# A change to a kernel

A Trainium2 kernel in Tile for eight cores. Each change is traced through the code before it is run; then its result is given, and at the end why.

## The inputs

From the reference program:

~~~python
kernel_name = 'mk_recurrent_d1_jaxref_r8_98e8c6'
~~~

The reference program's inputs, by name, type and shape, before any split over the cores:

~~~text
L0_attn_hidden_states: bfloat16 [8, 512, 128]
L0_attn_in_proj_w: bfloat16 [512, 128]
L0_attn_conv_w: bfloat16 [256, 32, 4]
L0_attn_conv_b: bfloat16 [256]
L0_attn_ln_g: bfloat16 [256]
L0_attn_ln_b: bfloat16 [256]
L0_attn_fc_w: bfloat16 [128, 256]
L0_attn_fc_b: bfloat16 [128]
L0_attn_cproj_w: bfloat16 [256, 128]
L0_attn_cproj_b: bfloat16 [256]
L0_attn_out_w: bfloat16 [128, 256]
L0_ffn_ln1_w: bfloat16 [128]
L0_ffn_ln1_b: bfloat16 [128]
L0_ffn_w_qkv: bfloat16 [128, 384]
L0_ffn_w_proj: bfloat16 [128, 128]
L0_ffn_ln2_w: bfloat16 [128]
L0_ffn_ln2_b: bfloat16 [128]
L0_ffn_gate_w: bfloat16 [128, 8]
L0_ffn_gate_b: bfloat16 [8]
L0_ffn_w1: bfloat16 [8, 128, 512]
L0_ffn_w2: bfloat16 [8, 512, 128]
~~~

## The kernel

This version passes the check below.

~~~python
import concourse.bass as bass
from concourse import mybir
F32 = mybir.dt.float32
BF = mybir.dt.bfloat16
I32 = mybir.dt.int32
AF = mybir.ActivationFunctionType
ALU = mybir.AluOpType
AX = mybir.AxisListType
ET = mybir.EngineType
EPS = 1e-5
SHIFT = 40.0
SCALE = 1.0 / (8.0 ** 0.5)
def input_shard_spec():
    return {"L0_attn_hidden_states": (("core_a", "core_b", "hbm"), None, None)}
def kernel(tc, ins, outs):
    nc = tc.nc
    out = outs[0]
    V, S, P, T = nc.vector, nc.scalar, nc.gpsimd, nc.tensor
    x_d = ins["L0_attn_hidden_states"]
    with tc.sbuf_pool(name="cst", bufs=1) as cst, tc.sbuf_pool(name="wk", bufs=2) as wk, \
         tc.sbuf_pool(name="pp", bufs=10) as pp, tc.psum_pool(name="ps", bufs=1) as ps:
        def sring(dt=F32):
            return ps.tile([128, 512], dt, name="sr", tag="sr", bufs=5)
        def misc(dt=F32):
            return ps.tile([128, 512], dt, name="ms", tag="ms", bufs=2)
        def cT(shape, dt, name):
            return cst.tile(shape, dt, name=name)
        region = tc.manual_schedule(engines={ET.PE, ET.Activation, ET.DVE, ET.Pool})
        region.__enter__()
        xt = cT([128, 4, 128], BF, "xt")
        nc.sync.dma_start(out=xt[:], in_=x_d[0].rearrange("(p t) d -> p t d", t=4))
        wqkv = cT([128, 384], BF, "wqkv")
        nc.scalar.dma_start(out=wqkv[:], in_=ins["L0_ffn_w_qkv"][:, :])
        rows1 = cT([2, 128], BF, "rows1")
        nc.sync.dma_start(out=rows1[0:1, :], in_=ins["L0_ffn_ln1_w"][:].unsqueeze(0))
        nc.sync.dma_start(out=rows1[1:2, :], in_=ins["L0_ffn_ln1_b"][:].unsqueeze(0))
        wprj_b = cT([128, 128], BF, "wprj_b")
        nc.sync.dma_start(out=wprj_b[:], in_=ins["L0_ffn_w_proj"][:, :])
        inw = cT([128, 4, 128], BF, "inw")
        nc.sync.dma_start(out=inw[:], in_=ins["L0_attn_in_proj_w"].rearrange("(c p) d -> p c d", p=128))
        rows = cT([11, 128], BF, "rows")
        for r, k in ((0, "L0_attn_ln_g"), (2, "L0_attn_ln_b"), (4, "L0_attn_conv_b"), (6, "L0_attn_cproj_b")):
            nc.sync.dma_start(out=rows[r:r + 2, :], in_=ins[k][:].rearrange("(c p) -> c p", c=2))
        nc.sync.dma_start(out=rows[8:9, :], in_=ins["L0_attn_fc_b"][:].unsqueeze(0))
        nc.sync.dma_start(out=rows[9:10, :], in_=ins["L0_ffn_ln2_w"][:].unsqueeze(0))
        nc.sync.dma_start(out=rows[10:11, :], in_=ins["L0_ffn_ln2_b"][:].unsqueeze(0))
        cvw = cT([128, 2, 32, 4], BF, "cvw")
        nc.sync.dma_start(out=cvw[:], in_=ins["L0_attn_conv_w"].rearrange("(c p) i k -> p c i k", p=128))
        gw_b = cT([128, 8], BF, "gw_b")
        nc.sync.dma_start(out=gw_b[:], in_=ins["L0_ffn_gate_w"][:, :])
        gb_b = cT([128, 8], BF, "gb_b")
        nc.sync.dma_start(out=gb_b[:], in_=ins["L0_ffn_gate_b"][:].partition_broadcast(128))
        l2w_b = cT([128, 128], BF, "l2w_b")
        nc.sync.dma_start(out=l2w_b[:], in_=ins["L0_ffn_ln2_w"][:].partition_broadcast(128))
        l2b_b = cT([128, 128], BF, "l2b_b")
        nc.sync.dma_start(out=l2b_b[:], in_=ins["L0_ffn_ln2_b"][:].partition_broadcast(128))
        fcw = cT([128, 256], BF, "fcw")
        nc.sync.dma_start(out=fcw[:], in_=ins["L0_attn_fc_w"][:, :])
        cpw = cT([128, 2, 128], BF, "cpw")
        nc.sync.dma_start(out=cpw[:], in_=ins["L0_attn_cproj_w"].rearrange("(c p) d -> p c d", p=128))
        ouw = cT([128, 256], BF, "ouw")
        nc.sync.dma_start(out=ouw[:], in_=ins["L0_attn_out_w"][:, :])
        w1 = cT([128, 8, 512], BF, "w1")
        nc.sync.dma_start(out=w1[:], in_=ins["L0_ffn_w1"].rearrange("e d h -> d e h"))
        w2 = cT([128, 4, 8, 128], BF, "w2")
        for i in range(4):
            nc.sync.dma_start(out=w2[:, i], in_=ins["L0_ffn_w2"][:, i * 128:(i + 1) * 128, :].rearrange("e p d -> p e d"))
        wz = cT([128, 512], BF, "wz")
        V.memset(wz[:], 0.0)
        sq0 = cT([128, 8], F32, "sq0")
        V.memset(sq0[:, 0:1], 1.0)
        S.activation(sq0[:, 1:2], sq0[:, 0:1], AF.Sqrt)
        pd = misc()
        for _ in range(13):
            T.matmul(pd[:], lhsT=wz[:, 0:128], rhs=wz[:], start=True, stop=True)
        io = cT([128, 128], I32, "io")
        P.iota(io[:], pattern=[[1, 128]], base=0, channel_multiplier=-1)
        pi = cT([128, 1], I32, "pi")
        P.iota(pi[:], pattern=[[1, 1]], base=0, channel_multiplier=1)
        rev = cT([128, 8], F32, "rev")
        P.iota(rev[:], pattern=[[-1, 8]], base=8, channel_multiplier=0, allow_small_or_imprecise_dtypes=True)
        vaug = cT([128, 4, 16, 32], F32, "vaug")
        P.memset(vaug[:], 1.0)
        cvA = cT([128, 2, 4, 128], BF, "cvA")
        idf = cT([128, 128], F32, "idf")
        V.tensor_scalar(idf[:], io[:], 0.0, None, op0=ALU.is_equal)
        idb = cT([128, 128], BF, "idb")
        V.tensor_copy(idb[:], idf[:])
        lq_i = cT([128, 1], I32, "lq_i")
        lk_i = cT([128, 1], I32, "lk_i")
        V.tensor_scalar(lq_i[:], pi[:], 3, 1, op0=ALU.logical_shift_right, op1=ALU.bitwise_and)
        V.tensor_scalar(lk_i[:], pi[:], 4, 1, op0=ALU.logical_shift_right, op1=ALU.bitwise_and)
        nlq = cT([128, 1], F32, "nlq")
        nlk = cT([128, 1], F32, "nlk")
        V.tensor_scalar(nlq[:], lq_i[:], -1.0, None, op0=ALU.mult)
        V.tensor_scalar(nlk[:], lk_i[:], -1.0, None, op0=ALU.mult)
        nsh = cT([128, 1], F32, "nsh")
        V.memset(nsh[:], -SHIFT)
        onb = cT([128, 128], BF, "onb")
        V.memset(onb[:], 1.0 / 256.0)
        on1 = cT([128, 128], BF, "on1")
        V.memset(on1[:], 1.0)
        st = cT([128, 4, 6], F32, "st")
        mv = cT([128, 4, 2], F32, "mv")
        for t in range(4):
            V.bn_stats(st[:, t], xt[:, t])
        for t in range(4):
            V.bn_aggr(mv[:, t], st[:, t])
        vv = cT([128, 2, 4], F32, "vv")
        V.tensor_scalar(vv[:, 0], mv[:, :, 1], 1.0 + EPS, EPS * EPS, op0=ALU.mult, op1=ALU.add)
        V.tensor_scalar(vv[:, 1], mv[:, :, 1], EPS, None, op0=ALU.add)
        sv = cT([128, 2, 4], F32, "sv")
        S.activation(sv[:], vv[:], AF.Sqrt)
        wqd = cT([128, 16, 4, 8], BF, "wqd")
        wkd = cT([128, 16, 4, 8], BF, "wkd")
        V.tensor_copy(wkd[:], wqkv[:, 128:256].rearrange("p (h i) -> p h i", i=8).unsqueeze(2).to_broadcast([128, 16, 4, 8]))
        rs = cT([128, 2, 4], F32, "rs")
        V.reciprocal(rs[:], sv[:])
        S.activation(sq0[:, 2:3], sq0[:, 0:1], AF.Exp)
        s1, r0 = rs[:, 0], rs[:, 1]
        xh = cT([128, 4, 128], F32, "xh")
        xn = cT([128, 4, 128], F32, "xn")
        xnb = cT([128, 4, 128], BF, "xnb")
        for t in range(4):
            V.tensor_scalar(xh[:, t], xt[:, t], mv[:, t, 0:1], s1[:, t:t + 1], op0=ALU.subtract, op1=ALU.mult)
        for t in range(4):
            P.tensor_scalar(xn[:, t], xt[:, t], mv[:, t, 0:1], r0[:, t:t + 1], op0=ALU.subtract, op1=ALU.mult)
        P.tensor_copy(xnb[:], xn[:])
        V.tensor_copy(wqd[:], wqkv[:, 0:128].rearrange("p (h i) -> p h i", i=8).unsqueeze(2).to_broadcast([128, 16, 4, 8]))
        pc = sring(BF)
        T.transpose(pc[:, 0:2], rows1[:], idb[0:2, 0:2])
        c1 = cT([128, 2], F32, "c1")
        V.tensor_copy(c1[:], pc[:, 0:2])
        t1f = cT([128, 512], F32, "t1f")
        t1h = cT([128, 512], BF, "t1h")
        t1l = cT([128, 512], BF, "t1l")
        for hf in range(2):
            pt = misc()
            for t in range(2):
                T.transpose(pt[:, t * 128:(t + 1) * 128], xh[:, 2 * hf + t], idf[:])
            hs_ = slice(256 * hf, 256 * hf + 256)
            S.activation(t1h[:, hs_], pt[:, 0:256], AF.Identity, bias=c1[:, 1:2], scale=c1[:, 0:1])
            V.tensor_scalar(t1f[:, hs_], pt[:, 0:256], c1[:, 0:1], c1[:, 1:2], op0=ALU.mult, op1=ALU.add)
            V.tensor_tensor(t1l[:, hs_], t1f[:, hs_], t1h[:, hs_], op=ALU.subtract)
        qT = cT([128, 4, 512], BF, "qT")
        kT = cT([128, 4, 512], BF, "kT")
        def qk_mm(g):
            r = []
            for w in (wkd, wqd):
                pq = sring() if g == 0 else misc()
                wg = w[:, 4 * g:4 * g + 4].rearrange("p h c i -> p (h c i)")
                T.matmul(pq[:], lhsT=wg, rhs=t1h[:], start=True, stop=False)
                T.matmul(pq[:], lhsT=wg, rhs=t1l[:], start=False, stop=True)
                r.append(pq)
            return r
        def qk_ev(g, r):
            for pq, dst, nl in ((r[0], kT, nlk), (r[1], qT, nlq)):
                hb = wk.tile([128, 512], BF, name="hb")
                S.activation(hb[:], pq[:], AF.Copy)
                V.scalar_tensor_tensor(dst[:, g], hb[:], nl[:], pq[:], op0=ALU.mult, op1=ALU.add)
        def s_quad(t, g):
            sp = [sring() for _ in range(4)]
            for kb in range(4):
                for j in range(4):
                    T.matmul(sp[j][:, kb * 128:(kb + 1) * 128],
                             lhsT=kT[32 * j:32 * j + 32, g, kb * 128:(kb + 1) * 128],
                             rhs=qT[32 * j:32 * j + 32, g, t * 128:(t + 1) * 128], start=True, stop=True)
            return sp
        def exps(sp):
            pe = []
            for j in range(4):
                p = pp.tile([128, 512], F32, name="pexp")
                S.activation(p[:], sp[j][:], AF.Exp, bias=nsh[:], scale=SCALE)
                pe.append(p)
            return pe
        def pvs(acc, g, pe):
            for kb in range(4):
                for j in range(4):
                    T.matmul(acc[32 * j:32 * j + 32, g], lhsT=vaug[:, kb, 4 * g + j, :],
                             rhs=pe[j][:, kb * 128:(kb + 1) * 128], start=kb == 0, stop=kb == 3,
                             tile_position=(0, 32 * j))
        gw = cT([128, 8], F32, "gw")
        gb = cT([128, 8], F32, "gb")
        wprj = cT([128, 128], F32, "wprj")
        l2w = cT([128, 128], F32, "l2w")
        l2b = cT([128, 128], F32, "l2b")
        cols = cT([128, 11], F32, "cols")
        sden = cT([128, 4, 16], F32, "sden")
        x1 = [cT([128, 128], F32, f"x1_{t}") for t in range(4)]
        oh = [cT([128, 8], F32, f"oh_{t}") for t in range(4)]
        xm = [cT([128, 8, 128], BF, f"xm_{t}") for t in range(4)]
        pre = [cT([128, 512], BF, f"pre_{t}") for t in range(4)]
        ost = cT([128, 4, 128], BF, "ost")
        sh = cT([128, 4, 128], F32, "sh")
        def newton1(var, nm, eps):
            v = wk.tile([128, 1], F32, name="nv" + nm)
            V.tensor_scalar(v[:], var, eps, None, op0=ALU.add)
            yi = wk.tile([128, 1], I32, name="ni" + nm)
            V.tensor_scalar(yi[:], v[:].bitcast(I32), 1, None, op0=ALU.logical_shift_right)
            y = wk.tile([128, 1], F32, name="ny" + nm)
            V.tensor_scalar(y[:].bitcast(I32), yi[:], -1.0, float(0x5F376908), op0=ALU.mult, op1=ALU.add)
            h = wk.tile([128, 1], F32, name="nh" + nm)
            V.tensor_scalar(h[:], v[:], -0.5, None, op0=ALU.mult)
            a = wk.tile([128, 1], F32, name="na" + nm)
            for c in (1.5008789, 1.5000006):
                V.scalar_tensor_tensor(a[:], y[:], h[:], y[:], op0=ALU.mult, op1=ALU.mult)
                V.scalar_tensor_tensor(y[:], a[:], c, y[:], op0=ALU.add, op1=ALU.mult)
            return y
        def chain(t, acc):
            yT = wk.tile([128, 4, 128], F32, name="yT")
            V.tensor_copy(yT[:], acc[:])
            yield
            py = misc()
            for g in range(4):
                T.transpose(py[:, g * 128:(g + 1) * 128], yT[:, g], idf[:])
            pyv = py[:].rearrange("p (h c) -> p h c", c=32)
            rc = wk.tile([128, 16], F32, name="rc")
            V.reciprocal(rc[:], pyv[:, :, 8])
            yn = wk.tile([128, 16, 8], F32, name="yn")
            V.tensor_tensor(yn[:], pyv[:, :, 0:8], rc[:].unsqueeze(2).to_broadcast([128, 16, 8]), op=ALU.mult)
            V.tensor_copy(sden[:, t], pyv[:, :, 8])
            yield
            pz = misc()
            T.transpose(pz[:, 0:128], yn[:].rearrange("p h i -> p (h i)"), idf[:])
            ynT = wk.tile([128, 128], F32, name="ynT")
            V.tensor_copy(ynT[:], pz[:, 0:128])
            yield
            po = misc()
            T.matmul(po[:, 0:128], lhsT=ynT[:], rhs=wprj[:], start=True, stop=True)
            V.tensor_tensor(x1[t][:], po[:, 0:128], xn[:, t], op=ALU.add)
            st2 = wk.tile([128, 6], F32, name="st2")
            V.bn_stats(st2[:], x1[t][:])
            mv2 = wk.tile([128, 2], F32, name="mv2")
            V.bn_aggr(mv2[:], st2[:])
            r2 = newton1(mv2[:, 1:2], "2", EPS)
            z = wk.tile([128, 128], F32, name="z")
            V.tensor_scalar(z[:], x1[t][:], mv2[:, 0:1], r2[:], op0=ALU.subtract, op1=ALU.mult)
            t2a = wk.tile([128, 128], F32, name="t2a")
            P.tensor_tensor(out=t2a[:], in0=z[:], in1=l2w[:], op=ALU.mult)
            t2b = wk.tile([128, 128], BF, name="t2b")
            P.tensor_tensor(out=t2b[:], in0=t2a[:], in1=l2b[:], op=ALU.add)
            yield
            yield
            pg = misc()
            T.transpose(pg[:, 0:128], z[:], idf[:])
            t2T = wk.tile([128, 128], F32, name="t2T")
            V.tensor_scalar(t2T[:], pg[:, 0:128], cols[:, 9:10], cols[:, 10:11], op0=ALU.mult, op1=ALU.add)
            yield
            pl = misc()
            T.matmul(pl[:, 0:8], lhsT=t2T[:], rhs=gw[:], start=True, stop=True)
            lg = wk.tile([128, 8], F32, name="lg")
            V.tensor_tensor(lg[:], pl[:, 0:8], gb[:], op=ALU.add)
            mx = wk.tile([128, 1], F32, name="mx")
            V.reduce_max(mx[:], lg[:], axis=AX.X)
            cand = wk.tile([128, 8], F32, name="cand")
            V.scalar_tensor_tensor(cand[:], lg[:], mx[:], rev[:], op0=ALU.is_equal, op1=ALU.mult)
            mx2 = wk.tile([128, 1], F32, name="mx2")
            V.reduce_max(mx2[:], cand[:], axis=AX.X)
            V.tensor_scalar(oh[t][:], cand[:], mx2[:], None, op0=ALU.is_equal)
            D = wk.tile([128, 8, 128], BF, name="D")
            for e in range(8):
                V.tensor_scalar(D[:, e], idb[:], oh[t][:, e:e + 1], None, op0=ALU.mult)
            yield
            yield
            for hf in range(2):
                px = misc()
                T.matmul(px[:], lhsT=t2b[:], rhs=D[:, 4 * hf:4 * hf + 4].rearrange("p e q -> p (e q)"), start=True, stop=True)
                if hf:
                    S.activation(xm[t][:, 4:8].rearrange("p e q -> p (e q)"), px[:], AF.Copy)
                else:
                    V.tensor_copy(xm[t][:, 0:4].rearrange("p e q -> p (e q)"), px[:])
                yield
        def moe_w1(t, fused):
            ph = misc()
            for i in range(4):
                for e in range(8):
                    T.matmul(ph[:, i * 128:(i + 1) * 128], lhsT=w1[:, e, i * 128:(i + 1) * 128], rhs=xm[t][:, e], start=e == 0, stop=e == 7)
                if i < 3:
                    yield
            if fused:
                S.activation(pre[t][:], ph[:], AF.Gelu_apprx_tanh)
            else:
                V.tensor_copy(pre[t][:], ph[:])
            yield
        def moe_gelu(t):
            S.activation(pre[t][:], pre[t][:], AF.Gelu_apprx_tanh)
        def moe_w2(t):
            sel = wk.tile([128, 8, 128], BF, name="sel")
            for hf in range(2):
                py = misc()
                for i in range(4):
                    T.matmul(py[:], lhsT=pre[t][:, i * 128:(i + 1) * 128], rhs=w2[:, i, 4 * hf:4 * hf + 4].rearrange("p e d -> p (e d)"), start=i == 0, stop=i == 3)
                if hf:
                    V.tensor_tensor(sel[:, 4:8], py[:].rearrange("p (e d) -> p e d", e=4),
                                    oh[t][:, 4:8].unsqueeze(2).to_broadcast([128, 4, 128]), op=ALU.mult)
                else:
                    for e in range(4):
                        S.activation(sel[:, e], py[:, e * 128:(e + 1) * 128], AF.Copy, scale=oh[t][:, e:e + 1])
                yield
            pf = misc()
            for e in range(8):
                T.matmul(pf[:, 0:128], lhsT=idb[:], rhs=sel[:, e], start=e == 0, stop=e == 7)
            f = wk.tile([128, 128], F32, name="f")
            V.tensor_tensor(f[:], pf[:, 0:128], x1[t][:], op=ALU.add)
            yield
            tf = wk.tile([128, 128], F32, name="tf")
            S.activation(tf[:], f[:], AF.Tanh, scale=0.5)
            fs = wk.tile([128, 128], F32, name="fs")
            P.tensor_tensor(out=fs[:], in0=f[:], in1=sh[:, t], op=ALU.mult)
            gg = wk.tile([128, 128], F32, name="gg")
            V.scalar_tensor_tensor(gg[:], tf[:], 1.0, fs[:], op0=ALU.add, op1=ALU.mult)
            V.tensor_tensor(ost[:, t], gg[:], xt[:, t], op=ALU.add)
            yield
        def sbranch():
            P.memset(cvA[:], 0.0)
            pT = misc(BF)
            T.transpose(pT[:, 0:11], rows[:], idb[0:11, 0:11])
            V.tensor_copy(cols[:], pT[:, 0:11])
            P.tensor_copy(wprj[:], wprj_b[:])
            P.tensor_copy(gw[:], gw_b[:])
            P.tensor_copy(gb[:], gb_b[:])
            P.tensor_copy(l2w[:], l2w_b[:])
            P.tensor_copy(l2b[:], l2b_b[:])
            yield
            pT = misc(BF)
            for c in range(4):
                T.transpose(pT[:, c * 128:(c + 1) * 128], inw[:, c], idb[:])
            inT = cT([128, 512], BF, "inT")
            V.tensor_copy(inT[:], pT[:])
            for c in range(2):
                for gg in range(4):
                    pr = slice(32 * gg, 32 * gg + 32)
                    P.tensor_copy(cvA[pr, c, :, 32 * gg:32 * gg + 32], cvw[pr, c].rearrange("p i k -> p k i"))
            yield
            pT = misc(BF)
            for t in range(4):
                T.transpose(pT[:, t * 128:(t + 1) * 128], xnb[:, t], idb[:])
            xnT = cT([128, 512], BF, "xnT")
            V.tensor_copy(xnT[:].rearrange("d (p t) -> d t p", t=4), pT[:].rearrange("d (t p) -> d t p", t=4))
            yield
            cvT = cT([128, 2, 4, 128], BF, "cvT")
            for c in range(2):
                pT = misc(BF)
                for k in range(4):
                    T.transpose(pT[:, k * 128:(k + 1) * 128], cvA[:, c, k], idb[:])
                V.tensor_copy(cvT[:, c].rearrange("p k o -> p (k o)"), pT[:])
                yield
            hT = cT([128, 2, 515], BF, "hT")
            P.memset(hT[:, :, 0:3], 0.0)
            g2 = cT([128, 2, 512], F32, "g2")
            for c in range(2):
                pm = misc()
                T.matmul(pm[:], lhsT=inT[:, c * 128:(c + 1) * 128], rhs=xnT[:], start=True, stop=True)
                V.tensor_copy(hT[:, c, 3:515], pm[:])
                yield
            for c in range(2):
                pm = misc()
                T.matmul(pm[:], lhsT=inT[:, 256 + c * 128:256 + (c + 1) * 128], rhs=xnT[:], start=True, stop=True)
                th = wk.tile([128, 512], F32, name="th")
                S.activation(th[:], pm[:], AF.Tanh, scale=0.5)
                V.scalar_tensor_tensor(g2[:, c], th[:], 1.0, pm[:], op0=ALU.add, op1=ALU.mult)
                yield
            pT = misc(BF)
            for c in range(2):
                T.transpose(pT[:, c * 128:(c + 1) * 128], fcw[:, c * 128:(c + 1) * 128], idb[:])
            for c in range(2):
                T.transpose(pT[:, 256 + c * 128:256 + (c + 1) * 128], ouw[:, c * 128:(c + 1) * 128], idb[:])
            fcT = cT([128, 4, 128], BF, "fcT")
            V.tensor_copy(fcT[:].rearrange("p c j -> p (c j)"), pT[:])
            ouT = fcT[:, 2:4]
            fcg = cT([128, 2, 128], BF, "fcg")
            for c in range(2):
                P.tensor_scalar(fcg[:, c], fcT[:, c], cols[:, c:c + 1], None, op0=ALU.mult)
            ouq = cT([128, 2, 128], BF, "ouq")
            P.tensor_scalar(ouq[:], ouT, 0.25, None, op0=ALU.mult)
            colb = cT([128, 2], BF, "colb")
            P.tensor_copy(colb[:], cols[:, 2:4])
            cpb2 = cT([128, 2], F32, "cpb2")
            P.tensor_scalar(cpb2[:], cols[:, 6:8], 2.0, None, op0=ALU.mult)
            yield
            h2 = cT([128, 2, 512], BF, "h2")
            hb2 = cT([128, 2, 512], BF, "hb2")
            for c in range(2):
                pm = misc()
                for k in range(4):
                    T.matmul(pm[:], lhsT=cvT[:, c, k], rhs=hT[:, c, k:k + 512], start=k == 0, stop=k == 3)
                V.scalar_tensor_tensor(h2[:, c], pm[:], cols[:, 4 + c:5 + c], g2[:, c], op0=ALU.add, op1=ALU.mult)
                P.tensor_scalar(hb2[:, c], h2[:, c], cpb2[:, c:c + 1], 1.0, op0=ALU.add, op1=ALU.mult)
                yield
            pm = misc()
            for c in range(2):
                T.matmul(pm[:, 0:128], lhsT=cpw[:, c], rhs=ouT[:, c], start=c == 0, stop=c == 1)
            for c in range(2):
                T.matmul(pm[:, 128:129], lhsT=fcT[:, c], rhs=colb[:, c:c + 1], start=c == 0, stop=c == 1)
            ocq = cT([128, 128], BF, "ocq")
            V.tensor_scalar(ocq[:], pm[:, 0:128], 0.25, None, op0=ALU.mult)
            fcb = cT([128, 1], F32, "fcb")
            V.tensor_tensor(fcb[:], pm[:, 128:129], cols[:, 8:9], op=ALU.add)
            fcbh = cT([128, 1], F32, "fcbh")
            V.tensor_scalar(fcbh[:], fcb[:], 0.5, None, op0=ALU.mult)
            yield
            pm = misc()
            for c in range(2):
                T.matmul(pm[:], lhsT=onb[:], rhs=h2[:, c], start=c == 0, stop=c == 1)
            hc = cT([128, 2, 512], BF, "hc")
            hs = cT([128, 2, 512], BF, "hs")
            for c in range(2):
                V.tensor_tensor(hc[:, c], h2[:, c], pm[:], op=ALU.subtract)
                P.tensor_tensor(out=hs[:, c], in0=hc[:, c], in1=hc[:, c], op=ALU.mult)
            yield
            yield
            yield
            pm = misc()
            for t in range(4):
                for c in range(2):
                    T.matmul(pm[:, t:t + 1], lhsT=hs[:, c, t * 128:(t + 1) * 128], rhs=onb[:, 0:1], start=c == 0, stop=c == 1)
            v = cT([128, 4], F32, "lv")
            V.tensor_scalar(v[:], pm[:, 0:4], 4 * EPS, None, op0=ALU.add)
            yi = cT([128, 4], I32, "li")
            V.tensor_scalar(yi[:], v[:].bitcast(I32), 1, None, op0=ALU.logical_shift_right)
            y = cT([128, 4], F32, "ly")
            V.tensor_scalar(y[:].bitcast(I32), yi[:], -1.0, float(0x5F376908), op0=ALU.mult, op1=ALU.add)
            a = cT([128, 4], F32, "la")
            for cc_ in (1.5008789, 1.5000006):
                V.tensor_tensor(a[:], y[:], y[:], op=ALU.mult)
                V.scalar_tensor_tensor(a[:], a[:], -0.5, v[:], op0=ALU.mult, op1=ALU.mult)
                V.scalar_tensor_tensor(y[:], a[:], cc_, y[:], op0=ALU.add, op1=ALU.mult)
            Dr = cT([128, 4, 128], BF, "Dr")
            for t in range(4):
                V.tensor_scalar(Dr[:, t], idb[:], y[:, t:t + 1], None, op0=ALU.mult)
            yield
            yield
            yield
            pm = misc()
            T.matmul(pm[:], lhsT=on1[:], rhs=Dr[:].rearrange("p t q -> p (t q)"), start=True, stop=True)
            rb = cT([128, 512], F32, "rb")
            S.activation(rb[:], pm[:], AF.Copy)
            yield
            pm = misc()
            for c in range(2):
                T.matmul(pm[:], lhsT=fcg[:, c], rhs=hc[:, c], start=c == 0, stop=c == 1)
            u = cT([128, 512], F32, "u")
            V.tensor_tensor(u[:], pm[:], rb[:], op=ALU.mult)
            th = wk.tile([128, 512], F32, name="th")
            S.activation(th[:], u[:], AF.Tanh, scale=0.5, bias=fcbh[:])
            ub = cT([128, 512], F32, "ub")
            P.tensor_scalar(ub[:], u[:], fcb[:], 1.0, op0=ALU.add, op1=ALU.mult)
            m2 = cT([128, 512], BF, "m2")
            V.scalar_tensor_tensor(m2[:], th[:], 1.0, ub[:], op0=ALU.add, op1=ALU.mult)
            yield
            yield
            yield
            pm = misc()
            tk = lambda a, t: a.rearrange("d (p t) -> d t p", t=4)[:, t]
            for t in range(4):
                tt = slice(t * 128, (t + 1) * 128)
                T.matmul(pm[:, tt], lhsT=tk(m2[:], t), rhs=ocq[:], start=True, stop=False)
                T.matmul(pm[:, tt], lhsT=tk(hb2[:, 0], t), rhs=ouq[:, 0], start=False, stop=False)
                T.matmul(pm[:, tt], lhsT=tk(hb2[:, 1], t), rhs=ouq[:, 1], start=False, stop=True)
            V.tensor_copy(sh[:].rearrange("p t d -> p (t d)"), pm[:])
            yield
        def step(g):
            return next(g, "end") != "end"
        fillers = []
        chains = []
        def pump():
            while chains:
                if step(chains[0]):
                    break
                chains.pop(0)
            while fillers:
                if step(fillers[0]):
                    break
                fillers.pop(0)
        r0_ = qk_mm(0)
        qk_ev(0, r0_)
        pv = misc()
        for t in range(4):
            T.matmul(pv[:, t * 128:(t + 1) * 128], lhsT=t1h[:, t * 128:(t + 1) * 128], rhs=wqkv[:, 256:384], start=True, stop=False)
            T.matmul(pv[:, t * 128:(t + 1) * 128], lhsT=t1l[:, t * 128:(t + 1) * 128], rhs=wqkv[:, 256:384], start=False, stop=True)
        sp = s_quad(0, 0)
        V.tensor_copy(vaug[:, :, :, 0:8], pv[:].rearrange("p (k h i) -> p k h i", k=4, i=8))
        qk_ev(1, qk_mm(1))
        fillers.append(sbranch())
        units = [(t, g) for t in range(4) for g in range(4)]
        acc = None
        for n, (t, g) in enumerate(units):
            if g == 0:
                acc = ps.tile([128, 4, 128], F32, name="acc", tag="acc", bufs=1)
            pe = exps(sp)
            if n + 1 < 16:
                sp = s_quad(*units[n + 1])
            if t == 0 and g < 2:
                qk_ev(g + 2, qk_mm(g + 2))
            if n > 1:
                pump()
            pvs(acc, g, pe)
            if n > 1:
                pump()
            if g == 3:
                chains.append(chain(t, acc))
                if t < 2:
                    fillers.append(moe_w1(t, False))
                if t < 3:
                    step(chains[0])
        def run(*gens):
            gens = list(gens)
            while gens:
                gens = [g for g in gens if step(g)]
        while fillers:
            pump()
        while len(chains) > 1:
            pump()
        def rest():
            yield from moe_w1(2, True)
            for t in range(2):
                moe_gelu(t)
            for t in range(3):
                yield from moe_w2(t)
        run(chains[0], rest())
        run(moe_w1(3, True))
        run(moe_w2(3))
        region.__exit__(None, None, None)
        every = cT([128, 8, 512], BF, "every")
        with tc.collective(replica_groups=[list(range(8))], shared_outs=[every[:]], sems=1) as cc:
            (recv,) = cc.sems
            cc.remote_dma_broadcast_einops(every[:], ost[:].rearrange("p t d -> p (t d)"), remote_sem=recv, repeat="R p f -> S p R f")
            cc.wait_inc(recv, 16, acquire=[every[:]])
        for b in range(8):
            (nc.sync if b % 2 else nc.scalar).dma_start(out=out[b].rearrange("(p t) d -> p t d", t=4), in_=every[:, b].rearrange("p (t d) -> p t d", t=4))
~~~

## The check

Each version is built for the chip and then run in the instruction-level simulator with its race detector on. The run must end, and the outputs must be finite and agree with the reference within bounds. A version can fail by a data race, a semaphore race, a deadlock, NaN or inf, wrong values, a read of memory that it has not written, or a refusal by the build. The simulator fills memory that was never written with NaN and refuses most reads of bytes that still belong to an earlier tile. Tile gives a tile its slot at its first write; tiles of one tag take their slots in the order in which the code first writes them, while other ready work may be reordered; a deadlock over slots is found when the kernel is built. The race detector takes semaphore waits and drains, with what follows from them, as order. Queue order serves between TensorE's matmuls and transposes, except in the row-tile case below; on another engine it does not order a compute instruction's write after an earlier compute instruction's read, whatever the distance. It also counts as data races, when nothing orders them, two engines on one PSUM bank and 32-partition quadrant, reads included; two matmuls from different row tiles of one tiling mode into one bank and quadrant; and two Pool instructions in which different Q7 cores both read or both write the same 16 partitions, the cores being counted from each operand's start partition. A wait on an engine's compute instruction covers its earlier compute instructions. Most reads of SBUF or PSUM bytes last written under another tensor's name are refused, padding included.

## Change 1, to the kernel above

~~~diff
--- before.py
+++ after.py
@@ -8,7 +8,7 @@
 AX = mybir.AxisListType
 ET = mybir.EngineType
 EPS = 1e-5
-SHIFT = 40.0
+SHIFT = 113.0
 SCALE = 1.0 / (8.0 ** 0.5)
 def input_shard_spec():
     return {"L0_attn_hidden_states": (("core_a", "core_b", "hbm"), None, None)}
@@ -70,7 +70,8 @@
         sq0 = cT([128, 8], F32, "sq0")
         V.memset(sq0[:, 0:1], 1.0)
         S.activation(sq0[:, 1:2], sq0[:, 0:1], AF.Sqrt)
-        pd = misc()
+        pd = sring()
+        pd2 = sring()
         for _ in range(13):
             T.matmul(pd[:], lhsT=wz[:, 0:128], rhs=wz[:], start=True, stop=True)
         io = cT([128, 128], I32, "io")
@@ -80,28 +81,34 @@
         rev = cT([128, 8], F32, "rev")
         P.iota(rev[:], pattern=[[-1, 8]], base=8, channel_multiplier=0, allow_small_or_imprecise_dtypes=True)
         vaug = cT([128, 4, 16, 32], F32, "vaug")
+        cvA = cT([128, 2, 4, 128], BF, "cvA")
         P.memset(vaug[:], 1.0)
-        cvA = cT([128, 2, 4, 128], BF, "cvA")
+        st = cT([128, 4, 6], F32, "st")
+        mv = cT([128, 4, 2], F32, "mv")
         idf = cT([128, 128], F32, "idf")
         V.tensor_scalar(idf[:], io[:], 0.0, None, op0=ALU.is_equal)
         idb = cT([128, 128], BF, "idb")
         V.tensor_copy(idb[:], idf[:])
-        lq_i = cT([128, 1], I32, "lq_i")
-        lk_i = cT([128, 1], I32, "lk_i")
-        V.tensor_scalar(lq_i[:], pi[:], 3, 1, op0=ALU.logical_shift_right, op1=ALU.bitwise_and)
-        V.tensor_scalar(lk_i[:], pi[:], 4, 1, op0=ALU.logical_shift_right, op1=ALU.bitwise_and)
+        ci = cT([128, 1], I32, "ci")
+        V.tensor_scalar(ci[:], pi[:], 3, 3, op0=ALU.logical_shift_right, op1=ALU.bitwise_and)
+        ri = cT([128, 1], I32, "ri")
+        V.tensor_scalar(ri[:], pi[:], 31, None, op0=ALU.bitwise_and)
+        e3 = cT([128, 1], F32, "e3")
+        V.tensor_scalar(e3[:], ci[:], 3.0, None, op0=ALU.is_equal)
         nlq = cT([128, 1], F32, "nlq")
         nlk = cT([128, 1], F32, "nlk")
-        V.tensor_scalar(nlq[:], lq_i[:], -1.0, None, op0=ALU.mult)
-        V.tensor_scalar(nlk[:], lk_i[:], -1.0, None, op0=ALU.mult)
-        nsh = cT([128, 1], F32, "nsh")
-        V.memset(nsh[:], -SHIFT)
-        onb = cT([128, 128], BF, "onb")
-        V.memset(onb[:], 1.0 / 256.0)
-        on1 = cT([128, 128], BF, "on1")
-        V.memset(on1[:], 1.0)
-        st = cT([128, 4, 6], F32, "st")
-        mv = cT([128, 4, 2], F32, "mv")
+        V.scalar_tensor_tensor(nlq[:], ci[:], 1.0, e3[:], op0=ALU.is_equal, op1=ALU.subtract)
+        V.scalar_tensor_tensor(nlk[:], ci[:], 2.0, e3[:], op0=ALU.is_equal, op1=ALU.subtract)
+        V.tensor_scalar(nlq[:], nlq[:], -1.0, None, op0=ALU.mult)
+        V.tensor_scalar(nlk[:], nlk[:], -1.0, None, op0=ALU.mult)
+        cbq = cT([128, 1], F32, "cbq")
+        cbk = cT([128, 1], F32, "cbk")
+        V.tensor_scalar(cbk[:], ri[:], 24.0, None, op0=ALU.is_equal)
+        V.tensor_scalar(cbq[:], cbk[:], -SHIFT, None, op0=ALU.mult)
+        wqd = cT([128, 16, 4, 8], BF, "wqd")
+        wkd = cT([128, 16, 4, 8], BF, "wkd")
+        P.memset(wqd[:, :, 3], 0.0)
+        P.memset(wkd[:, :, 3], 0.0)
         for t in range(4):
             V.bn_stats(st[:, t], xt[:, t])
         for t in range(4):
@@ -111,9 +118,7 @@
         V.tensor_scalar(vv[:, 1], mv[:, :, 1], EPS, None, op0=ALU.add)
         sv = cT([128, 2, 4], F32, "sv")
         S.activation(sv[:], vv[:], AF.Sqrt)
-        wqd = cT([128, 16, 4, 8], BF, "wqd")
-        wkd = cT([128, 16, 4, 8], BF, "wkd")
-        V.tensor_copy(wkd[:], wqkv[:, 128:256].rearrange("p (h i) -> p h i", i=8).unsqueeze(2).to_broadcast([128, 16, 4, 8]))
+        V.tensor_copy(wkd[:, :, 0:3], wqkv[:, 128:256].rearrange("p (h i) -> p h i", i=8).unsqueeze(2).to_broadcast([128, 16, 3, 8]))
         rs = cT([128, 2, 4], F32, "rs")
         V.reciprocal(rs[:], sv[:])
         S.activation(sq0[:, 2:3], sq0[:, 0:1], AF.Exp)
@@ -123,10 +128,6 @@
         xnb = cT([128, 4, 128], BF, "xnb")
         for t in range(4):
             V.tensor_scalar(xh[:, t], xt[:, t], mv[:, t, 0:1], s1[:, t:t + 1], op0=ALU.subtract, op1=ALU.mult)
-        for t in range(4):
-            P.tensor_scalar(xn[:, t], xt[:, t], mv[:, t, 0:1], r0[:, t:t + 1], op0=ALU.subtract, op1=ALU.mult)
-        P.tensor_copy(xnb[:], xn[:])
-        V.tensor_copy(wqd[:], wqkv[:, 0:128].rearrange("p (h i) -> p h i", i=8).unsqueeze(2).to_broadcast([128, 16, 4, 8]))
         pc = sring(BF)
         T.transpose(pc[:, 0:2], rows1[:], idb[0:2, 0:2])
         c1 = cT([128, 2], F32, "c1")
@@ -134,30 +135,41 @@
         t1f = cT([128, 512], F32, "t1f")
         t1h = cT([128, 512], BF, "t1h")
         t1l = cT([128, 512], BF, "t1l")
-        for hf in range(2):
-            pt = misc()
-            for t in range(2):
-                T.transpose(pt[:, t * 128:(t + 1) * 128], xh[:, 2 * hf + t], idf[:])
-            hs_ = slice(256 * hf, 256 * hf + 256)
-            S.activation(t1h[:, hs_], pt[:, 0:256], AF.Identity, bias=c1[:, 1:2], scale=c1[:, 0:1])
-            V.tensor_scalar(t1f[:, hs_], pt[:, 0:256], c1[:, 0:1], c1[:, 1:2], op0=ALU.mult, op1=ALU.add)
-            V.tensor_tensor(t1l[:, hs_], t1f[:, hs_], t1h[:, hs_], op=ALU.subtract)
+        h0, h1 = slice(0, 256), slice(256, 512)
+        pta, ptb = misc(), misc()
+        for t in range(4):
+            T.transpose((pta, ptb)[t // 2][:, (t % 2) * 128:(t % 2 + 1) * 128], xh[:, t], idf[:])
+        for _ in range(5):
+            T.matmul(pd2[:], lhsT=wz[:, 0:128], rhs=wz[:], start=True, stop=True)
+        S.activation(t1f[:, h0], pta[:, 0:256], AF.Identity, bias=c1[:, 1:2], scale=c1[:, 0:1])
+        V.tensor_scalar(t1f[:, h1], ptb[:, 0:256], c1[:, 0:1], c1[:, 1:2], op0=ALU.mult, op1=ALU.add)
+        V.tensor_copy(t1h[:, h0], t1f[:, h0])
+        V.tensor_copy(t1h[:, h1], t1f[:, h1])
+        P.tensor_tensor(out=t1l[:, h0], in0=t1f[:, h0], in1=t1h[:, h0], op=ALU.subtract)
+        V.tensor_tensor(t1l[:, h1], t1f[:, h1], t1h[:, h1], op=ALU.subtract)
+        V.tensor_copy(wqd[:, :, 0:3], wqkv[:, 0:128].rearrange("p (h i) -> p h i", i=8).unsqueeze(2).to_broadcast([128, 16, 3, 8]))
+        onb = cT([128, 128], BF, "onb")
+        V.memset(onb[:], 1.0 / 256.0)
+        on1 = cT([128, 128], BF, "on1")
+        V.memset(on1[:], 1.0)
+        for t in range(4):
+            P.tensor_scalar(xn[:, t], xt[:, t], mv[:, t, 0:1], r0[:, t:t + 1], op0=ALU.subtract, op1=ALU.mult)
+        P.tensor_copy(xnb[:], xn[:])
         qT = cT([128, 4, 512], BF, "qT")
         kT = cT([128, 4, 512], BF, "kT")
-        def qk_mm(g):
-            r = []
-            for w in (wkd, wqd):
-                pq = sring() if g == 0 else misc()
-                wg = w[:, 4 * g:4 * g + 4].rearrange("p h c i -> p (h c i)")
-                T.matmul(pq[:], lhsT=wg, rhs=t1h[:], start=True, stop=False)
-                T.matmul(pq[:], lhsT=wg, rhs=t1l[:], start=False, stop=True)
-                r.append(pq)
-            return r
-        def qk_ev(g, r):
-            for pq, dst, nl in ((r[0], kT, nlk), (r[1], qT, nlq)):
-                hb = wk.tile([128, 512], BF, name="hb")
-                S.activation(hb[:], pq[:], AF.Copy)
-                V.scalar_tensor_tensor(dst[:, g], hb[:], nl[:], pq[:], op0=ALU.mult, op1=ALU.add)
+        def qk_mm(g, which, alloc):
+            w = (wkd, wqd)[which]
+            pq = alloc()
+            wg = w[:, 4 * g:4 * g + 4].rearrange("p h c i -> p (h c i)")
+            T.matmul(pq[:], lhsT=wg, rhs=t1h[:], start=True, stop=False)
+            T.matmul(pq[:], lhsT=wg, rhs=t1l[:], start=False, stop=True)
+            return pq
+        def qk_hb(pq, which, sl=slice(0, 512)):
+            hb = wk.tile([128, 512], BF, name="hb", bufs=3)
+            S.activation(hb[:, sl], pq[:, sl], AF.Identity, bias=(cbk, cbq)[which][:])
+            return hb
+        def qk_st(g, pq, hb, which, sl=slice(0, 512)):
+            V.scalar_tensor_tensor((kT, qT)[which][:, g, sl], hb[:, sl], (nlk, nlq)[which][:], pq[:, sl], op0=ALU.mult, op1=ALU.add)
         def s_quad(t, g):
             sp = [sring() for _ in range(4)]
             for kb in range(4):
@@ -166,13 +178,10 @@
                              lhsT=kT[32 * j:32 * j + 32, g, kb * 128:(kb + 1) * 128],
                              rhs=qT[32 * j:32 * j + 32, g, t * 128:(t + 1) * 128], start=True, stop=True)
             return sp
-        def exps(sp):
-            pe = []
-            for j in range(4):
-                p = pp.tile([128, 512], F32, name="pexp")
-                S.activation(p[:], sp[j][:], AF.Exp, bias=nsh[:], scale=SCALE)
-                pe.append(p)
-            return pe
+        def exp1(spj):
+            p = pp.tile([128, 512], F32, name="pexp")
+            S.activation(p[:], spj[:], AF.Exp, scale=SCALE)
+            return p
         def pvs(acc, g, pe):
             for kb in range(4):
                 for j in range(4):
@@ -266,6 +275,7 @@
                 px = misc()
                 T.matmul(px[:], lhsT=t2b[:], rhs=D[:, 4 * hf:4 * hf + 4].rearrange("p e q -> p (e q)"), start=True, stop=True)
                 if hf:
+                    yield "a"
                     S.activation(xm[t][:, 4:8].rearrange("p e q -> p (e q)"), px[:], AF.Copy)
                 else:
                     V.tensor_copy(xm[t][:, 0:4].rearrange("p e q -> p (e q)"), px[:])
@@ -278,6 +288,7 @@
                 if i < 3:
                     yield
             if fused:
+                yield "a"
                 S.activation(pre[t][:], ph[:], AF.Gelu_apprx_tanh)
             else:
                 V.tensor_copy(pre[t][:], ph[:])
@@ -290,6 +301,7 @@
                 py = misc()
                 for i in range(4):
                     T.matmul(py[:], lhsT=pre[t][:, i * 128:(i + 1) * 128], rhs=w2[:, i, 4 * hf:4 * hf + 4].rearrange("p e d -> p (e d)"), start=i == 0, stop=i == 3)
+                yield "a"
                 if hf:
                     V.tensor_tensor(sel[:, 4:8], py[:].rearrange("p (e d) -> p e d", e=4),
                                     oh[t][:, 4:8].unsqueeze(2).to_broadcast([128, 4, 128]), op=ALU.mult)
@@ -357,6 +369,7 @@
                 pm = misc()
                 T.matmul(pm[:], lhsT=inT[:, 256 + c * 128:256 + (c + 1) * 128], rhs=xnT[:], start=True, stop=True)
                 th = wk.tile([128, 512], F32, name="th")
+                yield "a"
                 S.activation(th[:], pm[:], AF.Tanh, scale=0.5)
                 V.scalar_tensor_tensor(g2[:, c], th[:], 1.0, pm[:], op0=ALU.add, op1=ALU.mult)
                 yield
@@ -434,6 +447,7 @@
             pm = misc()
             T.matmul(pm[:], lhsT=on1[:], rhs=Dr[:].rearrange("p t q -> p (t q)"), start=True, stop=True)
             rb = cT([128, 512], F32, "rb")
+            yield "a"
             S.activation(rb[:], pm[:], AF.Copy)
             yield
             pm = misc()
@@ -442,6 +456,7 @@
             u = cT([128, 512], F32, "u")
             V.tensor_tensor(u[:], pm[:], rb[:], op=ALU.mult)
             th = wk.tile([128, 512], F32, name="th")
+            yield "a"
             S.activation(th[:], u[:], AF.Tanh, scale=0.5, bias=fcbh[:])
             ub = cT([128, 512], F32, "ub")
             P.tensor_scalar(ub[:], u[:], fcb[:], 1.0, op0=ALU.add, op1=ALU.mult)
@@ -459,59 +474,81 @@
                 T.matmul(pm[:, tt], lhsT=tk(hb2[:, 1], t), rhs=ouq[:, 1], start=False, stop=True)
             V.tensor_copy(sh[:].rearrange("p t d -> p (t d)"), pm[:])
             yield
-        def step(g):
-            return next(g, "end") != "end"
-        fillers = []
-        chains = []
-        def pump():
-            while chains:
-                if step(chains[0]):
-                    break
-                chains.pop(0)
-            while fillers:
-                if step(fillers[0]):
-                    break
-                fillers.pop(0)
-        r0_ = qk_mm(0)
-        qk_ev(0, r0_)
-        pv = misc()
+        class Bg:
+            def __init__(self, gen):
+                self.gen, self.tag = gen, None
+            def step(self):
+                self.tag = next(self.gen, "end")
+                return self.tag != "end"
+        def pump(q, slot):
+            while q:
+                if (q[0].tag == "a") != (slot == "a"):
+                    return
+                if q[0].step():
+                    return
+                q.pop(0)
+        fillers, chains = [], []
+        a128, arest = slice(0, 128), slice(128, 512)
+        k0 = qk_mm(0, 0, sring)
+        q0 = qk_mm(0, 1, sring)
+        k1 = qk_mm(1, 0, misc)
+        q1 = qk_mm(1, 1, misc)
+        hk0 = qk_hb(k0, 0)
+        qk_st(0, k0, hk0, 0)
+        hq0 = qk_hb(q0, 1, a128)
+        qk_st(0, q0, hq0, 1, a128)
+        hq0b = qk_hb(q0, 1, arest)
+        hk1 = qk_hb(k1, 0)
+        qk_st(1, k1, hk1, 0)
+        pv = sring()
         for t in range(4):
             T.matmul(pv[:, t * 128:(t + 1) * 128], lhsT=t1h[:, t * 128:(t + 1) * 128], rhs=wqkv[:, 256:384], start=True, stop=False)
             T.matmul(pv[:, t * 128:(t + 1) * 128], lhsT=t1l[:, t * 128:(t + 1) * 128], rhs=wqkv[:, 256:384], start=False, stop=True)
+        qk_st(0, q0, hq0b, 1, arest)
+        V.tensor_copy(vaug[:, :, :, 0:8], pv[:].rearrange("p (k h i) -> p k h i", k=4, i=8))
         sp = s_quad(0, 0)
-        V.tensor_copy(vaug[:, :, :, 0:8], pv[:].rearrange("p (k h i) -> p k h i", k=4, i=8))
-        qk_ev(1, qk_mm(1))
-        fillers.append(sbranch())
+        hq1 = qk_hb(q1, 1)
+        qk_st(1, q1, hq1, 1)
+        fillers.append(Bg(sbranch()))
         units = [(t, g) for t in range(4) for g in range(4)]
         acc = None
         for n, (t, g) in enumerate(units):
             if g == 0:
                 acc = ps.tile([128, 4, 128], F32, name="acc", tag="acc", bufs=1)
-            pe = exps(sp)
+            pe = [exp1(sp[0]), exp1(sp[1])]
+            if n in (1, 2):
+                for w in range(2):
+                    qk_st(g + 1, kq[w], qk_hb(kq[w], w), w)
+            pump(chains, "a")
+            pump(fillers, "a")
+            pe += [exp1(sp[2]), exp1(sp[3])]
             if n + 1 < 16:
                 sp = s_quad(*units[n + 1])
-            if t == 0 and g < 2:
-                qk_ev(g + 2, qk_mm(g + 2))
-            if n > 1:
-                pump()
             pvs(acc, g, pe)
-            if n > 1:
-                pump()
+            if n < 2:
+                kq = [qk_mm(g + 2, w, misc) for w in range(2)]
+            else:
+                for _ in range(2):
+                    pump(chains, "p")
+                    pump(fillers, "p")
             if g == 3:
-                chains.append(chain(t, acc))
+                chains.append(Bg(chain(t, acc)))
                 if t < 2:
-                    fillers.append(moe_w1(t, False))
-                if t < 3:
-                    step(chains[0])
+                    fillers.append(Bg(moe_w1(t, False)))
+                if len(chains) == 1 and t < 3:
+                    chains[0].step()
         def run(*gens):
-            gens = list(gens)
+            gens = [Bg(g) if not isinstance(g, Bg) else g for g in gens]
             while gens:
-                gens = [g for g in gens if step(g)]
-        while fillers:
-            pump()
+                gens = [g for g in gens if g.step()]
         while len(chains) > 1:
-            pump()
+            for k in "apap":
+                pump(chains, k)
+                pump(fillers, k)
         def rest():
+            for f in fillers:
+                while f.step():
+                    yield
             yield from moe_w1(2, True)
             for t in range(2):
                 moe_gelu(t)
~~~

### Trace

1. Hunks in order.
   - `SHIFT` goes from 40 to 113.
   - The warm-up tiles `pd`, `pd2` move to tag "sr" (5 banks).
   - `ci`, `ri`, `e3`, `cbq`, `cbk` replace `lq_i`, `lk_i`, `nsh`.
   - `wqd`/`wkd` get zeros in block c=3 from Pool and copies in 0:3.
   - The t1 section is split over ACT, DVE and Pool, and `xn` moves later.
   - `qk_mm`, `qk_hb`, `qk_st` replace `qk_mm`/`qk_ev` (`hb` bufs=3). `exp1` drops the bias.
   - Several generators gain `yield "a"` between a matmul into tag "ms" and its reader.
   - `Bg` and `pump(q, slot)` replace the old pump. The unit loop pumps differently and steps `chains[0]` at g==3 only when it is alone. `rest` drains the fillers.

2. Do the new columns still give the scores? For c = 0, 1, 2, 3, `nlq` is (ci==1) − e3, negated: 0, −1, 0, +1. `nlk` is 0, 0, −1, +1. So q rows are hi, lo, hi, const and k rows hi, hi, lo, const. In block 3 the weights are zero, so `pq` is 0 and the result is `hb`, which is the bias: 1 for k and −113 for q at row 24, 0 in rows 25 to 31. 113 is exact in bf16. The score becomes s − 113, and times 1/√8 the shift is 39.95 against the former 40, which cancels against the denominator column of `vaug`. Only the lo·lo product is lost. Values hold.

3. Are the new operands written before they are read? `P.memset(wqd[:, :, 3], 0.0)` with `V.tensor_copy(wqd[:, :, 0:3], ...)` covers all four blocks, and likewise for `wkd`. `hb` of q group 0 is written in [0,128) in one tile and [128,512) in another, and each `qk_st` reads the same slice. Pool's new subtract reads `t1f`, `t1h`, both SBUF, so the Trainium skill's ban on Pool touching PSUM is not met. `cbk` and `cbq` are [128,1] fp32 bias operands. All closed.

4. "sr" slots. First writes come in the order pd, pc, pd2, k0, q0, pv, then sp[0..3]. pv is the sixth and can take pd's bank, which has no reader. The quad takes banks of pc, pd2, k0, q0, or pv. Readers of k0 and q0 (`hq0b`, then `qk_st(0, q0, hq0b, 1, arest)`) and of pv stand before `s_quad(0, 0)`, and need only PE work before it. pd2 is never read, then overwritten by a row tile: the quad waits on `kT`, which waits on k0's matmuls, issued after pd2's. That wait covers pd2.

5. "ms" slots (2). pta, ptb, k1, q1: each has its reader before the next pair is needed. `kq` at n=0 takes both and is read at n=1; `kq` at n=1 is read at n=2, before the first "p" pump. From then on a head generator with tag "a" holds one bank and is refused by "p" pumps, so chains and fillers hold at most one each. A generator not paused takes one bank at a time beside the other's. `moe_w1` holds `ph` over its yields; the chain beside it holds one. No third holder.

6. "acc" has bufs=1, so a chain's first step, `V.tensor_copy(yT[:], acc[:])`, must be able to execute before the next t's `pvs` writes. Where does that step now fall? Count the yields in `chain`: 1 after yT, 2 after sden, 3 after ynT, 4 and 5 after t2b, 6 after t2T, 7 and 8 after D, 9 after hf=0, 10 is "a", 11 after the ACT copy, and step 12 ends.
   - n=3: chain 0 is appended and, being alone, does step 1.
   - n=4: the "a" pump returns (tag None); two "p" pumps do 2, 3.
   - n=5: 4, 5. n=6: 6, 7. n=7: 8, 9.
   - End of n=7: chain 1 is appended; `len(chains) == 1` is false, so no step.
   - n=8: `acc` becomes the third tile's predecessor's successor, that is t=2's tile. The "a" pump returns, since chain 0 stands at a plain yield. `pvs(acc, 0, pe)` is then issued. Chain 1 has not yet emitted its read of t=1's accumulator. The "p" pumps do step 10 (tag "a"), then return.
   - n=9: the "a" pump does step 11; `pvs` of group 1 is issued; the first "p" pump ends chain 0, pops it, and does chain 1's step 1, the yT copy.

7. Is the late copy harmless? It would be if nothing on DVE before it depended on PE work after the n=8 `pvs`. Before the change, n=12 had such a late copy for t=2, but the pump after `pvs` ended chain 1 and went straight to chain 2's yT copy, ahead of any filler. So that order alone is not a cycle. The filler work in n=8 decides now.

8. Filler steps, with "p" pumps from n=2. n=2: 1, 2. n=3: 3, 4 (first cvT). n=4: 5, 6. n=5: 7, then 8 ("a"). n=6: "a" does 9, "p" does 10 ("a"), the second "p" is refused. n=7: "a" does 11; "p" does 12 (fcT) and 13 (conv c=0). n=8: 14 and 15. Step 14 is conv c=1: four `T.matmul(pm[:], lhsT=cvT[:, c, k], ...)`, then `V.scalar_tensor_tensor(h2[:, c], pm[:], ...)`. Step 15 is the ocq product, again PE then DVE.

9. The cycle. The code runs inside `tc.manual_schedule(engines={ET.PE, ET.Activation, ET.DVE, ET.Pool})`, whose name and engine list say that each engine keeps the code's order.
   - PE: the n=8 `pvs` for t=2 waits for the one acc slot, held by t=1's tile until chain 1's yT copy.
   - DVE: that yT copy stands behind step 14's `h2` instruction.
   - That instruction waits for step 14's conv matmuls.
   - Those matmuls stand on PE behind the n=8 `pvs`.
   Each waits on the next, and the Trainium skill describes the DVE queue as strict FIFO and TensorE matmuls as starting in program order, so neither engine slips past. An offset of one or two filler steps changes nothing: steps 13 to 16 all pair a PE product with a DVE reader of it.

10. Remaining places. `moe_w1(0)` starts only after sbranch's 28 steps, well past chain 0's end at n=9. `rest` finishes the fillers before `moe_w2` reads `sh`. Those close.

11. Weighing. Arithmetic, operands and both other PSUM tags close. The accumulator tag does not: the extra "a" yield, the `len(chains) == 1` guard and the new pumps, whose plain steps come only after `pvs`, push chain 1's read past the t=2 write and behind filler work that depends on later PE work. If the region keeps code order this holds on every schedule, and a slot deadlock would be found when the kernel is built. The only doubt is whether DVE work may be hoisted in this region. Forecast: deadlock.

Verdict before the run: it deadlocks (chance of passing: 12 in 100).

### Result

The version deadlocked.

~~~text
concourse.bass_interp.DeadlockException: Deadlock detected!
Tile acc_882 (needed by I-911, InstMatmult from kernel.py::188) is waiting for a slot of tag 'acc' (without tag= or offset=, a tile's tag is its name) of pool 'ps' (bufs=1); all of that tag's slots are held by acc_588.
If the tiles on a line above must be live at the same time, raise bufs= for their tag or give some of them another tag.
Core 0, ins I-912, InstMatmult from kernel.py::188 deadlocked waiting for instruction I-911, InstMatmult from kernel.py::188 to start in instruction I-912
Core 0, ins I-913, InstMatmult from kernel.py::188 deadlocked waiting for instruction I-911, InstMatmult from kernel.py::188 to start in instruction I-913
Core 0, ins I-915, InstMatmult from kernel.py::188 deadlocked waiting for instruction I-913, InstMatmult from kernels/tile_own_d
~~~

## Trying a fix

Steps 6 to 9 found it: I-911 is the first matmul of the n=8 `pvs`, acc_882 is t=2's accumulator and acc_588 is t=1's, held for chain 1's late yT copy. The repair is to emit each yT copy before the next t's `pvs`. The message is cut at its end.

~~~diff
--- before.py
+++ after.py
@@ -536,6 +536,6 @@
                 if t < 2:
                     fillers.append(Bg(moe_w1(t, False)))
-                if len(chains) == 1 and t < 3:
-                    chains[0].step()
+                if t < 3:
+                    chains[-1].step()
         def run(*gens):
             gens = [Bg(g) if not isinstance(g, Bg) else g for g in gens]
~~~

The newly appended chain now emits its yT copy at n=3, 7 and 11, ahead of the next accumulator's first write, so t=2's case is mended too. That step takes no PSUM bank and leaves the tag plain. Recounted, chains 0, 1 and 2 end before their `moe_w1` starts, and at most two "ms" tiles are held. What remains is a value fault that the deadlock hid, such as the dropped lo·lo product. Chance of passing: 86 in 100.

The patched version passed the check.

The run confirms that the acc cycle is gone, no second one lay behind it, and the feared value fault from the dropped lo·lo product is absent within the check's bounds; the patched version was not run on a chip. The patch cures the fault for the check. It gives up only the guard's deferral of the yT copies of chains 1 and 2; the rest of the change stays. The t=3 accumulator has no successor, so it needs no such step.

## Why change 1 failed

With `bufs=1`, the last read of one accumulator has to be emitted before the first `pvs` of the next t, or at least ahead of any DVE work that waits for matmuls behind that `pvs`. Before change 1 the first held for t=1: chain 0 had one yield fewer, `step(chains[0])` at n=7 took its tenth, and the pump before the n=8 `pvs` ended it and emitted chain 1's copy. For t=2 only the second held.

On a chip. The build stops while the instructions are being ordered, so no program exists and nothing reaches a chip.

The trace in hindsight. The forecast was right. No step that the verdict rests on proves to be false. Two side remarks are too broad: step 1 says that `pd2` moves to tag "sr", but it is new; step 5 says that a generator with tag "a" holds one bank, but at the yield before `S.activation(th[:], u[:], ...)` the reader of `pm` is already emitted, which leaves its bound on banks intact. Steps 6 to 9 decided it. Step 7's account of t=2 at n=12 in the old kernel holds; it leaves out t=1, where the old pump put the copy before the n=8 `pvs`. Step 9 rested on a reading of `tc.manual_schedule` from its name and engine list; the deadlock fits that reading, and so does the pass of the patched version, which emits the copies, and with them the later steps of chains 1 and 2, earlier. The DVE half of the cycle rests on the code, since the printed message shows only PE instructions.

To carry over. When yields or guards change in a generator-driven schedule with a single-slot tag, count the steps to find where each tile's last reader is emitted relative to the next tile's first write, and check what the reader's engine must pass first.
